# A change to a kernel

A Trainium2 kernel in raw Bass. Each change is traced through the code before it is run; then its result is given, and at the end why.

## The inputs

From the reference program:

~~~python
kernel_name = 'mk_xattn_ffn_d1_seqx_r2_62bb82'
~~~

The reference program's inputs, by name, type and shape:

~~~text
x: float32 [2, 2048, 512]
ctx_1024: float32 [2, 128, 512]
L0_xattn_Wq: float32 [512, 512]
L0_xattn_Wkv: float32 [512, 1024]
L0_ffn_w_gate: float32 [1536, 512]
L0_ffn_w_up: float32 [1536, 512]
L0_ffn_w_down: float32 [512, 1536]
~~~

## The kernel

This version passes the check below. Parts that the changes do not touch are left out, as marked.

~~~python
from contextlib import ExitStack
import concourse.bass as bass
from concourse import mybir
P = 128
B, S, D = 2, 2048, 512
KV = 128
I = 1536
T = B * S
EPS = 1e-5
QMAX = 32767.0
TINY = 1e-12
BLK = 32
NG = T // 512
TI = 4
KC = D // P
OC = I // P
UPG = OC // 2
NU = NG * UPG
GPB = NG // B
UW = 1024
NBLK = OC * D // BLK
SCALE = float(D) ** -0.5
ROUND = 12582912.0
PV_LAG = TI + 3
X2_LAG = PV_LAG + 1
H_LAG = X2_LAG + TI + 3
W_SLOT = NG * TI + 4
WTOP = 2048.0
# ... lines 29 to 31 left out
U16 = mybir.dt.uint16
I32 = mybir.dt.int32
ALU = mybir.AluOpType
ACT = mybir.ActivationFunctionType
AX = mybir.AxisListType
RMAX = bass.bass_isa.ReduceOp.max
def need(eng, sem, value):
    if isinstance(value, int) and value <= 0:
        return
    eng.wait_ge(sem, value)
def build(nc, x, ctx_in, wq_in, wkv_in, wg_in, wu_in, wd_in, out):
    x_v = x.rearrange("b (p j i) d -> b j p (i d)", p=P, j=GPB, i=TI)
    out_v = out.rearrange("b (p j i) d -> b j p (i d)", p=P, j=GPB, i=TI)
    gate_d = nc.dram_tensor("gate_park", [NU, P, UW], F32).ap()
    up_d = nc.dram_tensor("up_park", [NU, P, UW], F32).ap()
    x2_d = nc.dram_tensor("x2_park", [NG, P, TI * D], F32).ap()
    wd_d = nc.dram_tensor("wdown_park", [P, 12288], F16).ap()
    with ExitStack() as stack:
        def sem(name):
            return stack.enter_context(nc.semaphore(name))
        big = stack.enter_context(nc.sbuf_tensor("big", [P, 51200], F32))
        small = stack.enter_context(nc.sbuf_tensor("small", [P, 1840], F32))
        ps = stack.enter_context(nc.psum_tensor("ps", [P, 8, 512], F32))
        def part(start, words):
            return big[:, start:start + words]
        def cut(start, words):
            return small[:, start:start + words]
        X = part(0, 16384).rearrange("p (g i d) -> p g i d", g=NG, i=TI)
        XT = part(0, 16384).bitcast(F16).rearrange("p (g l k t) -> p g l k t", g=NG, l=2, k=KC)
        OT = part(0, 12288).bitcast(F16).rearrange("p (s l c t) -> p s l c t", s=2, l=2, c=OC)
        ring6 = part(12288, 4096).rearrange("p (s w) -> p s w", s=4)
# ... lines 63 to 65 left out
        HT = part(HT0, 16384).rearrange("p (g k t) -> p g k t", g=NG, k=KC)
# ... lines 67 to 69 left out
        KT = part(HT0 + 6144, 1024).rearrange("p (k s) -> p k s", k=KC)
# ... lines 71 to 76 left out
        WG = part(32768, 6144).bitcast(F16).rearrange("p (l k o) -> p l k o", l=2, k=KC)
        WN = part(38912, 6144)
        U0 = 45056
        WU = part(U0, 6144).bitcast(F16).rearrange("p (l k o) -> p l k o", l=2, k=KC)
        WD = part(U0, 6144).bitcast(F16).rearrange("p (l c n) -> p l c n", l=2, c=OC)
        M = part(U0, 1024).rearrange("p (k b s) -> p k b s", k=KC, b=B)
        V = part(U0 + 1024, 1024).rearrange("p (b d) -> p b d", b=B)
# ... lines 84 to 88 left out
        Q = part(HT0, 24576).bitcast(I16).rearrange("p (u w) -> p u w", u=NU)
        up_out = part(40960, 2048).rearrange("p (s w) -> p s w", s=2)
        AHEAD = 4
# ... lines 92 to 94 left out
        def gate_in(j, late):
            return sweep_own[:, j] if j < 2 else (sweep_late if late else sweep_early)[:, j - 2]
# ... lines 97 to 115 left out
        bmax = cut(544, 192)
# ... lines 117 to 120 left out
        aq = cut(0, 1024).bitcast(I16).rearrange("p (s w) -> p s w", s=2)
        sigq = cut(1024, 512).bitcast(U16)
# ... lines 123 to 125 left out
        scol = cut(1640, 2)
# ... lines 127 to 131 left out
        col = {n: sc[:, k:k + 1] for k, n in enumerate(names)}
        x_ld = [sem(f"x_ld{g}") for g in range(NG)]
        ctx_ld, wq_ld, wk_ld, wv_ld = sem("ctx_ld"), sem("wq_ld"), sem("wk_ld"), sem("wv_ld")
        wn_ld = [sem(f"wn_ld{m}") for m in range(3)]
        consts = sem("consts")
        pro_mm, pro_ev, pro_c = sem("pro_mm"), sem("pro_ev"), sem("pro_c")
        ve1_d, rs1_d = sem("ve1_d"), sem("rs1_d")
# ... lines 139 to 142 left out
                                                           ("bn1_d", "mv1_d", "negm_d", "ssq_d", "ve2_d", "rs2_d", "h2_d"))
        ht_mm, ht_ev, hcol_d, x2_st = sem("ht_mm"), sem("ht_ev"), sem("hcol_d"), sem("x2_st")
        w_blk, w_inv, w_rnd, w_deq = sem("w_blk"), sem("w_inv"), sem("w_rnd"), sem("w_deq")
        wt_mm, wt_hi, wt_lo, wd_st, wd_ld = sem("wt_mm"), sem("wt_hi"), sem("wt_lo"), sem("wd_st"), sem("wd_ld")
        link = sem("link")
        col_max, col_all = sem("col_max"), sem("col_all")
        xinv_d, hq_d, hhi_d, hlo_d = sem("xinv_d"), sem("hq_d"), sem("hhi_d"), sem("hlo_d")
        g_mm, g_ev, g_mx = sem("g_mm"), sem("g_ev"), sem("g_mx")
        g_st = [sem("g_st0"), sem("g_st1")]
        u_mm, u_ev, u_mx = sem("u_mm"), sem("u_ev"), sem("u_mx")
        u_st = [sem("u_st0"), sem("u_st1")]
        g_ld = [sem(f"g_ld{j}") for j in range(6)]
        sinv_d, gs_d, si_d = sem("sinv_d"), sem("gs_d"), sem("si_d")
        ginv_d, q_d, aq_d, sig_d, r_d, a_mx, b_d = (sem(n) for n in
                                                  ("ginv_d", "q_d", "aq_d", "sig_d", "r_d", "a_mx", "b_d"))
        uinv_d, au_d, ag_d, pu_d, po_d, o_mx = (sem(n) for n in ("uinv_d", "au_d", "ag_d", "pu_d", "po_d", "o_mx"))
        r5_ld = [sem(f"r5_ld{s}") for s in range(6)]
        r6_ld = [sem(f"r6_ld{s}") for s in range(4)]
# ... lines 161 to 165 left out
        def batch(g):
            return g // GPB
        @block.sync
        def _(sp):
# ... lines 170 to 172 left out
            for g in range(NG):
                sp.dma_start(X[:, g].rearrange("p i d -> p (i d)"), x_v[g // GPB, g % GPB]).then_inc(x_ld[g], 16)
                if g == 0:
                    sp.dma_start(wkv[:, :, D:2 * D],
                                 wkv_in.rearrange("(k p) n -> p k n", p=P)[:, :, D:2 * D]).then_inc(wv_ld, 16)
                if g == 2:
                    sp.dma_start(WN.rearrange("p (c d) -> p c d", c=OC),
                                 wg_in.rearrange("(c p) d -> p c d", p=P)).then_inc(wn_ld[0], 16)
            with nc.sync.Fori(0, NG) as g:
                sp.wait_ge(x2_d_s, TI * g + TI)
                sp.dma_start(x2_d[g], X[:, g].rearrange("p i d -> p (i d)")).then_inc(x2_st, 16)
            sp.wait_ge(wt_lo, OC)
            sp.dma_start(WN.rearrange("p (c d) -> p c d", c=OC),
                         wu_in.rearrange("(c p) d -> p c d", p=P)).then_inc(wn_ld[1], 16)
            def park_gate(g):
                for n in range(UPG):
                    sp.wait_ge(g_ev, g * UPG + n + 1)
                    sp.dma_start(gate_d[g * UPG + n], gate_out[:, n % 2]).then_inc(g_st[n % 2], 16)
            with nc.sync.Fori(0, 4) as g:
                park_gate(g)
            sp.wait_ge(wt_lo, 2 * OC)
            sp.dma_start(WN.rearrange("p (h n) -> p h n", h=KC),
                         wd_in.rearrange("(h p) n -> p h n", p=P)).then_inc(wn_ld[2], 16)
            with nc.sync.Fori(4, NG) as g:
                park_gate(g)
            sp.wait_ge(wt_lo, 3 * OC)
            sp.dma_start(wd_d, wd_prep.rearrange("p l c n -> p (l c n)")).then_inc(wd_st, 16)
            for s in range(2):
                sp.wait_ge(g_st[s], 16 * NU // 2)
            def fetch_gate(v, j, late):
                need(sp, a_mx, v - 5)
                sp.dma_start(gate_in(j, late), gate_d[v]).then_inc(g_ld[j], 16)
            def park_up(n, s):
                sp.wait_ge(u_ev, n + 1)
                sp.dma_start(up_d[n], up_out[:, s]).then_inc(u_st[s], 16)
            def group_a(g, last_late):
                for n in range(UPG):
                    park_up(g * UPG + n, n % 2)
                    for k in (2 * n + AHEAD, 2 * n + AHEAD + 1):
                        fetch_gate(12 * g + k, k % 6, last_late and k >= 12)
# ... lines 213 to 225 left out
            with nc.sync.Fori(4, 6) as g:
                for n in range(UPG):
                    park_up(g * UPG + n, n % 2)
            sp.wait_ge(u_mm, 6 * UPG)
            for k in range(6):
                sp.dma_start(ring5[:, k], up_d[k]).then_inc(r5_ld[k], 16)
            with nc.sync.Fori(6, NG) as g:
                for n in range(UPG):
                    park_up(g * UPG + n, n % 2)
            sp.wait_ge(wd_st, 16)
            sp.wait_ge(u_mm, NU)
            sp.dma_start(WD.rearrange("p l c n -> p (l c n)"), wd_d).then_inc(wd_ld, 16)
            for s in range(4):
                sp.dma_start(ring6[:, s], up_d[s]).then_inc(r6_ld[s], 16)
            for s in range(2):
                sp.wait_ge(u_st[s], 16 * NU // 2)
            with nc.sync.Fori(1, NU // 6) as t:
                for s in range(6):
                    sp.wait_ge(o_mx, 6 * t + s - 5)
                    sp.dma_start(ring5[:, s], up_d[6 * t + s]).then_inc(r5_ld[s], 16)
            sp.wait_ge(x2_st, 16 * NG)
            sp.wait_ge(o_mx, NU)
            def fetch_x2(g, r):
                sp.dma_start(x2_in[:, r], x2_d[g, :, r * UW:(r + 1) * UW]).then_inc(x2_ld[r], 16)
            def store_out(b, j, g, r):
                sp.wait_ge(fin_d, 2 * g + r + 1)
                sp.dma_start(out_v[b, j, :, r * UW:(r + 1) * UW], x2_in[:, r]).then_inc(out_st[r], 16)
            def fetch_up(n, s):
                sp.wait_ge(uq_d, n - 3)
                sp.dma_start(ring6[:, s], up_d[n]).then_inc(r6_ld[s], 16)
            for r in range(2):
                fetch_x2(0, r)
# ... lines 258 to 287 left out
        def _(pool):
# ... lines 289 to 294 left out
            pool.wait_ge(consts, 4)
            def rstd1(g):
                r = rs1[:, TI * g:TI * g + TI]
                pool.wait_ge(ve1_d, g + 1)
                nc.gpsimd.tensor_tensor(r, ve1[:, TI * g:TI * g + TI], half[:, TI * g:TI * g + TI],
                                        ALU.pow).then_inc(rs1_d, 1)
                pool.wait_ge(rs1_d, 2 * g + 1)
                nc.gpsimd.tensor_scalar(r, r, SCALE, 1.0, ALU.mult, ALU.mult).then_inc(rs1_d, 1)
            for g in range(3):
                rstd1(g)
            def all_max(k, src, dst):
                pool.wait_ge(col_max, k + 1)
                nc.gpsimd.partition_all_reduce(col[dst], col[src], P, RMAX).then_inc(col_all, 1)
            def quant_weights(at, blocks, base):
                w = WN[:, bass.ds(at * blocks * BLK, blocks * BLK)]
                wb = w.rearrange("p (n e) -> p n e", e=BLK)
                inv = binv[:, bass.ds(at * blocks, blocks)].unsqueeze(2).to_broadcast([P, blocks, BLK])
                scl = bscl[:, bass.ds(at * blocks, blocks)].unsqueeze(2).to_broadcast([P, blocks, BLK])
                nc.gpsimd.tensor_tensor(wb, wb, inv, ALU.mult).then_inc(w_inv, 1)
                pool.wait_ge(w_inv, base + at + 1)
                nc.gpsimd.tensor_scalar(w, w, ROUND, 1.0, ALU.add, ALU.mult).then_inc(w_rnd, 1)
                pool.wait_ge(w_rnd, 2 * base + 2 * at + 1)
                nc.gpsimd.tensor_scalar(w, w, -ROUND, 1.0, ALU.add, ALU.mult).then_inc(w_rnd, 1)
                pool.wait_ge(w_rnd, 2 * base + 2 * at + 2)
                nc.gpsimd.tensor_tensor(wb, wb, scl, ALU.mult).then_inc(w_deq, 1)
            def normalise(g):
                c = bass.ds(TI * g, TI)
                pool.wait_ge(ve2_d, g + 1)
                nc.gpsimd.tensor_tensor(rs2[:, c], ve[:, c], half[:, c], ALU.pow).then_inc(rs2_d, 1)
                pool.wait_ge(rs2_d, g + 1)
                for i in range(TI):
                    need(pool, ht_mm, TI * g + i - 3)
                    nc.gpsimd.tensor_scalar(h2[:, i], X[:, g, i], negm[:, bass.ds(TI * g + i, 1)],
                                            rs2[:, bass.ds(TI * g + i, 1)], ALU.add, ALU.mult).then_inc(h2_d, 1)
            all_max(0, "wmx0", "wall0")
            pool.wait_ge(w_blk, 1)
            for at in range(3):
                quant_weights(at, NBLK // 8, 0)
            rstd1(3)
            for g in range(NG):
# ... lines 335 to 351 left out
            def gate_int(v):
                pool.wait_ge(g_ld[v % 6], 16 * (v // 6) + 16)
                if v >= 40:
                    pool.wait_ge(a_mx, 36)
                nc.gpsimd.tensor_scalar(Q[:, v], gate_in(v % 6, v >= 36), col["ginv"], 1.0,
                                        ALU.mult, ALU.mult).then_inc(q_d, 1)
# ... lines 358 to 379 left out
        def _(pe):
            def turn(dst, src):
                return nc.tensor.transpose(dst, src, ident)
# ... lines 383 to 402 left out
            def value(b):
                for k in range(KC):
                    mm = nc.tensor.matmul(ps[:, 4 + b], ctxT[:, k, b], wkv[:, k, D:2 * D],
                                          start=(k == 0), stop=(k == KC - 1))
                mm.then_inc(pro_mm, 1)
# ... lines 408 to 423 left out
            NT = NG * TI
            def turn_x(n):
                need(pe, xt_ev, n - 1)
                for k in range(KC):
                    mm = turn(ps[:, n % 2, k * P:(k + 1) * P], X[:, n // TI, n % TI, k * P:(k + 1) * P])
                mm.then_inc(xt_mm, 1)
            def scores(n):
                g, i = n // TI, n % TI
                if i == 0:
                    need(pe, exp_d, TI * (g - 1))
                pe.wait_ge(xt_ev, n + 1)
                for k in range(KC):
                    mm = nc.tensor.matmul(ps[:, 2 + g % 2, i * P:(i + 1) * P], xTs[:, n % 2, k], M[:, k, batch(g)],
                                          start=(k == 0), stop=(k == KC - 1))
                mm.then_inc(sc_mm, 1)
            def turn_p(g):
                need(pe, pt_ev, g)
                for i in range(TI):
                    pe.wait_ge(exp_d, TI * g + i + 1)
                    mm = turn(ps[:, 4, i * P:(i + 1) * P], Pe[:, i])
                mm.then_inc(pt_mm, 1)
            def attend(n):
                pe.wait_ge(pt_ev, n // TI + 1)
                need(pe, x2_d_s, n - 1)
                nc.tensor.matmul(ps[:, 5 + n % 2], PTs[:, n % TI], V[:, batch(n // TI)],
                                 start=True, stop=True).then_inc(av_mm, 1)
            def turn_h(n):
                need(pe, ht_ev, n)
                pe.wait_ge(h2_d, n + 1)
                for k in range(KC):
                    mm = turn(ps[:, 7, k * P:(k + 1) * P], h2[:, n % 4, k * P:(k + 1) * P])
                mm.then_inc(ht_mm, 1)
            def turn_weights(m, c, bank, gap):
                if c == 0:
                    pe.wait_ge(w_deq, 8 + m)
                if c >= gap:
                    pe.wait_ge(wt_lo, m * OC + c - gap + 1)
                for k in range(KC):
                    at = k * I + c * P if m == 2 else c * D + k * P
                    mm = turn(ps[:, bank, k * P:(k + 1) * P], WN[:, at:at + P])
                mm.then_inc(wt_mm, 1)
# ... lines 465 to 484 left out
            def unit(w, g, n, done):
                for j in range(2):
                    o = (2 * n + j) * P
                    for k in range(KC):
                        for a, b in ((0, 0), (1, 0), (0, 1)):
                            mm = nc.tensor.matmul(ps[:, 2 * (n % 2) + j], w[:, a, k, o:o + P], XT[:, g, b, k],
                                                  start=(k == 0 and a + b == 0), stop=(k == KC - 1 and b == 1))
                mm.then_inc(done, 1)
            def product(w, g, mm_sem, ev_sem, turned=None):
                for n in range(UPG):
                    need(pe, ev_sem, g * UPG + n - 1)
                    unit(w, g, n, mm_sem)
                    if turned is not None:
                        for c in (2 * n, 2 * n + 1):
                            turn_weights(turned, c, 4 + c % 4, 4)
            def gate(g, turned=None):
                pe.wait_ge(hlo_d, g + KC)
                product(WG, g, g_mm, g_ev, turned)
            pe.wait_ge(wt_lo, OC)
            gate(0)
            with nc.tensor.Fori(1, 3) as g:
                gate(g)
            gate(3, 1)
            with nc.tensor.Fori(4, 7) as g:
                gate(g)
            gate(7, 2)
            pe.wait_ge(wt_lo, 2 * OC)
            pe.wait_ge(g_ev, NU)
            product(WU, 0, u_mm, u_ev)
            with nc.tensor.Fori(1, NG) as g:
                product(WU, g, u_mm, u_ev)
            def down(g, s):
                need(pe, fin_d, 2 * g - 2)
                for n in range(UPG):
                    pe.wait_ge(olo_d, g * UPG + n + 1)
                    for i in range(TI):
                        for c in (2 * n, 2 * n + 1):
                            for a, b in ((0, 0), (0, 1), (1, 0)):
                                mm = nc.tensor.matmul(ps[:, 4 * s + i], OT[:, s, a, c, i * P:(i + 1) * P], WD[:, b, c],
                                                      start=(c == 0 and a + b == 0), stop=(c == OC - 1 and a == 1))
                        if n == UPG - 1 and i % 2:
                            mm.then_inc(dn_mm, 1)
            pe.wait_ge(wd_ld, 16)
            pe.wait_ge(u_ev, NU)
            down(0, 0)
            down(1, 1)
# ... lines 531 to 534 left out
        def _(act):
            def copy(dst, src):
                return nc.scalar.activation(dst, src, ACT.Copy)
            for b in range(B):
# ... lines 539 to 553 left out
            NT = NG * TI
            def take_xT(n):
                act.wait_ge(xt_mm, n + 1)
                need(act, sc_mm, n - 1)
                copy(xTs[:, n % 2], ps[:, n % 2].rearrange("p (k t) -> p k t", k=KC)).then_inc(xt_ev, 1)
            def exps(n):
                g, i = n // TI, n % TI
                act.wait_ge(nmax_d, g + 1)
                need(act, pt_mm, g)
                nc.scalar.activation(Pe[:, i], ps[:, 2 + g % 2, i * P:(i + 1) * P], ACT.Exp, bias=nmax[:, n:n + 1],
                                     scale=rs1[:, n:n + 1], accum_out=rsum[:, n:n + 1]).then_inc(exp_d, 1)
            def take_pT(g):
                act.wait_ge(pt_mm, g + 1)
                need(act, av_mm, TI * g)
                copy(PTs, ps[:, 4].rearrange("p (i t) -> p i t", i=TI)).then_inc(pt_ev, 1)
            def spread(n):
                act.wait_ge(negm_d, n + 1)
                need(act, ssq_d, n)
                nc.scalar.activation(squares, X[:, n // TI, n % TI], ACT.Square, bias=negm[:, n:n + 1],
                                     accum_out=ssq[:, n:n + 1]).then_inc(ssq_d, 1)
            def take_hT(n):
                act.wait_ge(ht_mm, n + 1)
                t = (n % TI) * P
                copy(HT[:, n // TI, :, t:t + P], ps[:, 7].rearrange("p (k t) -> p k t", k=KC)).then_inc(ht_ev, 1)
            def weights_hi(m, c, bank):
                act.wait_ge(wt_mm, m * OC + c + 1)
                src = ps[:, bank]
                if m == 2:
                    dst = wd_prep[:, 0, c]
                else:
                    dst = (WG, WU)[m][:, 0, :, c * P:(c + 1) * P]
                    src = src.rearrange("p (k o) -> p k o", k=KC)
                copy(dst, src).then_inc(wt_hi, 1)
# ... lines 587 to 608 left out
            def h_int(g):
                need(act, hlo_d, g + KC - 2 if g > 1 else 0)
                nc.scalar.activation(hq[:, g % 2], HT[:, g].rearrange("p k t -> p (k t)"), ACT.Copy,
                                     scale=col["xinv"]).then_inc(hq_d, 1)
            h_int(1)
            def take_gate(g, turned=None):
                for n in range(UPG):
                    act.wait_ge(g_mm, g * UPG + n + 1)
                    need(act, g_mx, g * UPG + n - 1)
                    if not (isinstance(g, int) and g == 0 and n < 2):
                        act.wait_ge(g_st[n % 2], 16 * (g * (UPG // 2) + n // 2))
                    copy(gate_out[:, n % 2], ps[:, 2 * (n % 2):2 * (n % 2) + 2].rearrange("p b w -> p (b w)")).then_inc(g_ev, 1)
                    if isinstance(g, int) and g == 0 and n + 2 < NG:
                        h_int(n + 2)
                    if turned is not None:
                        for c in (2 * n, 2 * n + 1):
                            weights_hi(turned, c, 4 + c % 4)
            take_gate(0)
            with nc.scalar.Fori(1, 3) as g:
                take_gate(g)
            take_gate(3, 1)
            with nc.scalar.Fori(4, 7) as g:
                take_gate(g)
            take_gate(7, 2)
            def take_up(n, s, first):
                act.wait_ge(u_mm, n + 1)
                if not first:
                    act.wait_ge(u_mx, n - 1)
                    act.wait_ge(u_st[s], 8 * (n - s))
                copy(up_out[:, s], ps[:, 2 * s:2 * s + 2].rearrange("p b w -> p (b w)")).then_inc(u_ev, 1)
            def sweep_a(g, k, late):
                v = 12 * g + k
                act.wait_ge(g_ld[k % 6], 32 * g + 16 * (k // 6) + 16)
                need(act, a_mx, v - 1)
                nc.scalar.activation(aq[:, k % 2], gate_in(k % 6, late), ACT.Abs, scale=col["ginv"]).then_inc(aq_d, 1)
            def sigmoid(g, k, late):
                v = 12 * g + k
                act.wait_ge(q_d, v + 1)
                act.wait_ge(aq_d, v + 1)
                nc.scalar.activation(gate_in(k % 6, late), Q[:, v], ACT.Sigmoid, scale=col["gsc"]).then_inc(sig_d, 1)
            def sweep_b(g, k):
                v = 12 * (g - 4) + k
                if isinstance(g, int) and g == 4 and k < 6:
                    act.wait_ge(a_mx, NU - 5 + k)
                else:
                    act.wait_ge(b_d, v - 5)
                nc.scalar.activation(gate_in(k % 6, True), Q[:, v], ACT.Sigmoid, scale=col["gsc"]).then_inc(sig_d, 1)
            def group_a(g, late=False):
                for n in range(UPG):
                    sweep_a(g, 2 * n, late)
                    sigmoid(g, 2 * n, late)
                    take_up(g * UPG + n + 1, (n + 1) % 2, isinstance(g, int) and g == 0 and n < 1)
                    sweep_a(g, 2 * n + 1, late)
                    sigmoid(g, 2 * n + 1, late)
            def group_b(g):
                for n in range(UPG):
                    sweep_b(g, 2 * n)
                    if not (isinstance(g, int) and g * UPG + n == NU - 1):
                        take_up(g * UPG + n + 1, (n + 1) % 2, False)
                    sweep_b(g, 2 * n + 1)
            act.wait_ge(wt_lo, 3 * OC)
            take_up(0, 0, True)
            act.wait_ge(ginv_d, 1)
            group_a(0)
            with nc.scalar.Fori(1, 3) as g:
                group_a(g)
            group_a(3, True)
            group_b(4)
            with nc.scalar.Fori(5, NG - 1) as g:
                group_b(g)
            group_b(NG - 1)
            act.wait_ge(uinv_d, 1)
            act.wait_ge(b_d, NU)
            for s in range(2):
                act.wait_ge(u_st[s], 16 * NU // 2)
            def magnitudes(t, k):
                s = k % 6
                n = 12 * t + k
                act.wait_ge(r5_ld[s], 16 * (2 * t + k // 6) + 16)
                need(act, o_mx, n - 3)
                nc.scalar.activation(qa5[:, k % 4], ring5[:, s], ACT.Abs, scale=col["uinv"]).then_inc(au_d, 1)
                nc.scalar.activation(qb5[:, k % 4], Q[:, n], ACT.Abs).then_inc(ag_d, 1)
# ... lines 691 to 697 left out
            def up_int(t, k):
                s = k % 4
                n = 12 * t + k
                act.wait_ge(r6_ld[s], 16 * (3 * t + k // 4) + 16)
                need(act, oq_d, n - 1)
                nc.scalar.activation(qa[:, k % 2], ring6[:, s], ACT.Copy, scale=col["uinv"]).then_inc(uq_d, 1)
# ... lines 704 to 710 left out
        def _(dve):
            count = [0]
            def linked(ins):
                count[0] += 1
                ins.then_inc(link, 1)
                dve.wait_ge(link, count[0])
            def scalar2(dst, src, s1, s2, op0=ALU.mult, op1=ALU.mult):
                linked(nc.vector.tensor_scalar(dst, src, s1, s2, op0, op1))
            linked(nc.vector.memset(scol, 0.0))
            linked(nc.vector.memset(ocol, 0.0))
            def block_scales(m):
                dve.wait_ge(wn_ld[m], 16)
                linked(nc.vector.tensor_reduce(bmax, WN.rearrange("p (n e) -> p n e", e=BLK), AX.X, ALU.max,
                                               apply_absolute_value=True))
                scalar2(bscl, bmax, 1.0 / 7.0, TINY, ALU.mult, ALU.max)
                linked(nc.vector.reciprocal(binv, bscl))
                nc.vector.tensor_reduce(col[f"wmx{m}"], bscl, AX.X, ALU.max).then_inc(col_max, 1)
            def common_scale(m, k):
                dve.wait_ge(col_all, k + 1)
                linked(nc.vector.tensor_scalar(col["rpw"].bitcast(I32), col[f"wall{m}"].bitcast(I32), 0x7F800000, None,
                                               ALU.bitwise_and))
                scalar2(col[f"pw{m}"], col["rpw"], 1.0 / WTOP, 1.0)
                linked(nc.vector.reciprocal(col["rpw"], col[f"pw{m}"]))
                nc.vector.tensor_scalar(bscl, bscl, col["rpw"], None, ALU.mult).then_inc(w_blk, 1)
            NT = NG * TI
            def stats1(n):
                if n % TI == 0:
                    dve.wait_ge(x_ld[n // TI], 16)
                nc.vector.bn_stats(bn[:, n], X[:, n // TI, n % TI]).then_inc(bn1_d, 1)
            def var1(g):
                dve.wait_ge(bn1_d, TI * g + TI)
                for i in range(TI):
                    nc.vector.bn_aggr(mv[:, i], bn[:, TI * g + i]).then_inc(mv1_d, 1)
                dve.wait_ge(mv1_d, TI * g + TI)
                nc.vector.tensor_scalar(ve1[:, TI * g:TI * g + TI], mv[:, 0:TI, 1], EPS, None,
                                        ALU.add).then_inc(ve1_d, 1)
            def score_max(g):
                c = slice(TI * g, TI * g + TI)
                dve.wait_ge(sc_mm, TI * g + TI)
                nc.vector.tensor_reduce(smax[:, c], ps[:, 2 + g % 2].rearrange("p (i s) -> p i s", i=TI), AX.X,
                                        ALU.max).then_inc(smax_d, 1)
                dve.wait_ge(smax_d, g + 1)
                dve.wait_ge(rs1_d, 2 * g + 2)
                nc.vector.scalar_tensor_tensor(nmax[:, c], smax[:, c], -1.0, rs1[:, c], ALU.mult,
                                               ALU.mult).then_inc(nmax_d, 1)
            def residual(n):
                g, i = n // TI, n % TI
                if i == 0:
                    dve.wait_ge(exp_d, TI * g + TI)
                    nc.vector.reciprocal(rinv[:, n:n + TI], rsum[:, n:n + TI]).then_inc(rinv_d, 1)
                    dve.wait_ge(rinv_d, g + 1)
                dve.wait_ge(av_mm, n + 1)
                nc.vector.scalar_tensor_tensor(X[:, g, i], ps[:, 5 + n % 2], rinv[:, n:n + 1], X[:, g, i],
                                               ALU.mult, ALU.add, accum_out=xsum[:, n:n + 1]).then_inc(x2_d_s, 1)
            def mean2(n):
                dve.wait_ge(x2_d_s, n + 1)
                nc.vector.tensor_scalar(negm[:, n:n + 1], xsum[:, n:n + 1], -1.0 / D, None, ALU.mult).then_inc(negm_d, 1)
            def var2(g):
                c = slice(TI * g, TI * g + TI)
                dve.wait_ge(ssq_d, TI * g + TI)
                nc.vector.tensor_scalar(ve[:, c], ssq[:, c], 1.0 / D, EPS, ALU.mult, ALU.add).then_inc(ve2_d, 1)
            def h_max(n):
                dve.wait_ge(ht_ev, n + 1)
                t = (n % TI) * P
                nc.vector.tensor_reduce(hcol[:, n:n + 1], HT[:, n // TI, :, t:t + P], AX.XY, ALU.max,
                                        apply_absolute_value=True).then_inc(hcol_d, 1)
            def weights_lo(m, c, bank):
                dve.wait_ge(wt_hi, m * OC + c + 1)
                src = ps[:, bank]
                if m == 2:
                    hi, lo = wd_prep[:, 0, c], wd_prep[:, 1, c]
                else:
                    hi, lo = ((WG, WU)[m][:, l, :, c * P:(c + 1) * P] for l in range(2))
                    src = src.rearrange("p (k o) -> p k o", k=KC)
                nc.vector.tensor_tensor(lo, src, hi, ALU.subtract).then_inc(wt_lo, 1)
            for n in range(2 * TI):
                stats1(n)
                if n % TI == TI - 1:
                    var1(n // TI)
            dve.wait_ge(pro_mm, 13)
            dve.wait_ge(pro_ev, 11)
            for k in range(KC):
# ... lines 793 to 795 left out
            for n in range(NT + H_LAG + 3):
# ... lines 797 to 805 left out
                    mean2(n - X2_LAG)
                if n % TI == 1 and X2_LAG + TI < n <= NT + X2_LAG + 1:
                    var2((n - 1 - X2_LAG) // TI - 1)
                if n == 3:
                    block_scales(0)
                    common_scale(0, 0)
                if H_LAG + 1 < n <= NT + H_LAG + 1:
                    h_max(n - H_LAG - 2)
                if W_SLOT + 1 < n <= W_SLOT + OC + 1:
                    weights_lo(0, n - W_SLOT - 2, (n - 2) % 4)
            def quant_scale(scale, inv, tmp, rec, whole, factor):
                scalar2(col[tmp], col[whole], factor, 1.0 / QMAX)
                scalar2(col[scale], col[tmp], TINY, None, ALU.max, ALU.bypass)
                linked(nc.vector.reciprocal(col[rec], col[scale]))
                return nc.vector.tensor_scalar(col[inv], col[rec], factor, None, ALU.mult)
# ... lines 821 to 831 left out
            def split_h(g):
                hi, lo = (XT[:, g, l].rearrange("p k t -> p (k t)") for l in range(2))
                dve.wait_ge(hq_d, g + KC)
                nc.vector.tensor_copy(hi, hq[:, g % 2]).then_inc(hhi_d, 1)
                dve.wait_ge(hhi_d, g + KC)
                nc.vector.tensor_tensor(lo, hq[:, g % 2], hi, ALU.subtract).then_inc(hlo_d, 1)
            split_h(1)
            scalar2(col["fg"], col["xs"], col["pw0"], 1.0)
            def gate_max(g, turned=None):
                for n in range(UPG):
                    dve.wait_ge(g_ev, g * UPG + n + 1)
                    nc.vector.tensor_reduce(gcol[:, bass.ds(g * UPG + n, 1)], gate_out[:, n % 2], AX.X, ALU.max,
                                            apply_absolute_value=True).then_inc(g_mx, 1)
                    if isinstance(g, int) and g == 0 and n + 2 < NG:
                        split_h(n + 2)
                    if turned is not None:
                        for c in (2 * n, 2 * n + 1):
                            weights_lo(turned, c, 4 + c % 4)
            gate_max(0)
            block_scales(1)
            common_scale(1, 2)
            with nc.vector.Fori(1, 3) as g:
                gate_max(g)
            gate_max(3, 1)
            gate_max(4)
            block_scales(2)
            common_scale(2, 3)
            with nc.vector.Fori(5, 7) as g:
                gate_max(g)
            gate_max(7, 2)
            dve.wait_ge(g_mx, NU)
            nc.vector.tensor_reduce(col["gmx"], gcol, AX.X, ALU.max).then_inc(col_max, 1)
            dve.wait_ge(col_all, 5)
            quant_scale("gsc", "ginv", "gt", "grc", "gall", col["fg"]).then_inc(ginv_d, 1)
            scalar2(col["fu"], col["xs"], col["pw1"], 1.0)
            def up_max(n, s):
                dve.wait_ge(u_ev, n + 1)
                nc.vector.tensor_reduce(ucol[:, bass.ds(n, 1)], up_out[:, s], AX.X, ALU.max,
                                        apply_absolute_value=True).then_inc(u_mx, 1)
            def round_sig(v, j, late, base):
                dve.wait_ge(sig_d, base + v + 1)
                need(dve, a_mx if base == 0 else b_d, v)
                nc.vector.tensor_scalar(sigq, gate_in(j, late), 65536.0, 65535.0, ALU.mult, ALU.min).then_inc(r_d, 1)
            def act_max(v, j, late):
                dve.wait_ge(aq_d, v + 1)
                dve.wait_ge(r_d, v + 1)
                s = j % 2
                nc.vector.tensor_tensor_reduce(gate_in(j, late), aq[:, s], sigq, 1.0, scol[:, s:s + 1], ALU.mult, ALU.max,
                                               scol[:, s:s + 1]).then_inc(a_mx, 1)
            def act_int(m):
                v = 2 * m
                dve.wait_ge(r_d, NU + m + 1)
                nc.vector.scalar_tensor_tensor(Q[:, v], Q[:, v], col["sinv"], sigq, ALU.mult, ALU.mult).then_inc(b_d, 1)
            def act_int_odd(m, j, s):
                v = 2 * m + 1
                dve.wait_ge(gs_d, m + 1)
                dve.wait_ge(si_d, m + 1)
                nc.vector.scalar_tensor_tensor(Q[:, v], gate_in(j, True).bitcast(I32), 65535.0, gate_s[:, s],
                                               ALU.min, ALU.mult).then_inc(b_d, 1)
            def slot_a(n):
                v = 2 * n
                round_sig(v, v % 6, v >= 36, 0)
                up_max(n, n % 2)
                act_max(v, v % 6, v >= 36)
                round_sig(v + 1, (v + 1) % 6, v >= 36, 0)
                act_max(v + 1, (v + 1) % 6, v >= 36)
            def group_b(g):
                for n in range(UPG):
                    v = 12 * (g - 4) + 2 * n
                    round_sig(v, 2 * n % 6, True, NU)
                    up_max(g * UPG + n, n % 2)
                    act_int(6 * (g - 4) + n)
                    act_int_odd(6 * (g - 4) + n, (2 * n + 1) % 6, n % 2)
            for n in range(NU // 2):
                slot_a(n)
            dve.wait_ge(a_mx, NU)
            nc.vector.tensor_reduce(col["smx"], scol, AX.X, ALU.max).then_inc(col_max, 1)
            scalar2(col["su"], col["gsc"], 1.0 / 65536.0, 1.0)
            dve.wait_ge(col_all, 6)
            quant_scale("ssc", "sinv", "st", "src", "sall", col["su"]).then_inc(sinv_d, 1)
            dve.wait_ge(sinv_d, 1)
            group_b(4)
            with nc.vector.Fori(5, NG) as g:
                group_b(g)
            dve.wait_ge(u_mx, NU)
            nc.vector.tensor_reduce(col["umx"], ucol, AX.X, ALU.max).then_inc(col_max, 1)
            dve.wait_ge(col_all, 7)
            quant_scale("usc", "uinv", "ut", "urc", "uall", col["fu"]).then_inc(uinv_d, 1)
# ... lines 920 to 958 left out
            def finish(g, s):
                for r in range(2):
                    dve.wait_ge(dn_mm, 2 * g + r + 1)
                    dve.wait_ge(x2_ld[r], 16 * g + 16)
                    nc.vector.scalar_tensor_tensor(x2_in[:, r], ps[:, 4 * s + 2 * r:4 * s + 2 * r + 2].rearrange("p b w -> p (b w)"),
                                                   col["fin"], x2_in[:, r], ALU.mult, ALU.add).then_inc(fin_d, 1)
# ... lines 965 to 977 left out
_INS = ['x', 'ctx_1024', 'L0_xattn_Wq', 'L0_xattn_Wkv', 'L0_ffn_w_gate', 'L0_ffn_w_up', 'L0_ffn_w_down']
_OUTS = [((B, S, D), 'float32')]
def kernel(**inputs):
# ... lines 981 to 986 left out
    for name in _INS:
        a = _np.ascontiguousarray(inputs[name])
        arrays[f"in_{name}_dram"] = a
        args.append(nc.dram_tensor(f"in_{name}_dram", a.shape, _mybir.dt.from_np(a.dtype), kind="ExternalInput").ap())
    for i, (shape, dtype) in enumerate(_OUTS):
        dt = _mybir.dt.from_np(_np.dtype(dtype))
        args.append(nc.dram_tensor(f"out_{i}_dram", shape, dt, kind="ExternalOutput").ap())
# ... lines 994 to 998 left out
~~~

## The check

Each version is built for the chip and then run in the instruction-level simulator with its race detector on. The run must end, and the outputs must be finite and agree with the reference within bounds. A version can fail by a data race, a semaphore race, a deadlock, NaN or inf, wrong values, a read of memory that it has not written, or a refusal by the build. The simulator fills memory that was never written with NaN and refuses most reads of bytes that still belong to an earlier tile.

## Change 1, to the kernel above

~~~diff
--- before.py
+++ after.py
@@ -132,7 +132,8 @@
         col = {n: sc[:, k:k + 1] for k, n in enumerate(names)}
         x_ld = [sem(f"x_ld{g}") for g in range(NG)]
         ctx_ld, wq_ld, wk_ld, wv_ld = sem("ctx_ld"), sem("wq_ld"), sem("wk_ld"), sem("wv_ld")
-        wn_ld = [sem(f"wn_ld{m}") for m in range(3)]
+        wg_ld = [sem("wg_ld0"), sem("wg_ld1")]
+        wn_ld = {m: sem(f"wn_ld{m}") for m in (1, 2)}
         consts = sem("consts")
         pro_mm, pro_ev, pro_c = sem("pro_mm"), sem("pro_ev"), sem("pro_c")
         ve1_d, rs1_d = sem("ve1_d"), sem("rs1_d")
@@ -143,7 +144,8 @@
                                                            ("bn1_d", "mv1_d", "negm_d", "ssq_d", "ve2_d", "rs2_d", "h2_d"))
         ht_mm, ht_ev, hcol_d, x2_st = sem("ht_mm"), sem("ht_ev"), sem("hcol_d"), sem("x2_st")
         w_blk, w_inv, w_rnd, w_deq = sem("w_blk"), sem("w_inv"), sem("w_rnd"), sem("w_deq")
-        wt_mm, wt_hi, wt_lo, wd_st, wd_ld = sem("wt_mm"), sem("wt_hi"), sem("wt_lo"), sem("wd_st"), sem("wd_ld")
+        wt_mm, wt_hi, wt_lo, wd_st = sem("wt_mm"), sem("wt_hi"), sem("wt_lo"), sem("wd_st")
+        wd_ld = [sem("wd_ld0"), sem("wd_ld1")]
         link = sem("link")
         col_max, col_all = sem("col_max"), sem("col_all")
         xinv_d, hq_d, hhi_d, hlo_d = sem("xinv_d"), sem("hq_d"), sem("hhi_d"), sem("hlo_d")
@@ -175,9 +177,10 @@
                 if g == 0:
                     sp.dma_start(wkv[:, :, D:2 * D],
                                  wkv_in.rearrange("(k p) n -> p k n", p=P)[:, :, D:2 * D]).then_inc(wv_ld, 16)
-                if g == 2:
-                    sp.dma_start(WN.rearrange("p (c d) -> p c d", c=OC),
-                                 wg_in.rearrange("(c p) d -> p c d", p=P)).then_inc(wn_ld[0], 16)
+                if g < 2:
+                    c = slice(g * OC // 2, (g + 1) * OC // 2)
+                    sp.dma_start(WN.rearrange("p (c d) -> p c d", c=OC)[:, c],
+                                 wg_in.rearrange("(c p) d -> p c d", p=P)[:, c]).then_inc(wg_ld[g], 16)
             with nc.sync.Fori(0, NG) as g:
                 sp.wait_ge(x2_d_s, TI * g + TI)
                 sp.dma_start(x2_d[g], X[:, g].rearrange("p i d -> p (i d)")).then_inc(x2_st, 16)
@@ -193,10 +196,11 @@
             sp.wait_ge(wt_lo, 2 * OC)
             sp.dma_start(WN.rearrange("p (h n) -> p h n", h=KC),
                          wd_in.rearrange("(h p) n -> p h n", p=P)).then_inc(wn_ld[2], 16)
-            with nc.sync.Fori(4, NG) as g:
+            with nc.sync.Fori(4, NG - 1) as g:
                 park_gate(g)
             sp.wait_ge(wt_lo, 3 * OC)
             sp.dma_start(wd_d, wd_prep.rearrange("p l c n -> p (l c n)")).then_inc(wd_st, 16)
+            park_gate(NG - 1)
             for s in range(2):
                 sp.wait_ge(g_st[s], 16 * NU // 2)
             def fetch_gate(v, j, late):
@@ -232,17 +236,20 @@
             with nc.sync.Fori(6, NG) as g:
                 for n in range(UPG):
                     park_up(g * UPG + n, n % 2)
-            sp.wait_ge(wd_st, 16)
-            sp.wait_ge(u_mm, NU)
-            sp.dma_start(WD.rearrange("p l c n -> p (l c n)"), wd_d).then_inc(wd_ld, 16)
-            for s in range(4):
-                sp.dma_start(ring6[:, s], up_d[s]).then_inc(r6_ld[s], 16)
             for s in range(2):
                 sp.wait_ge(u_st[s], 16 * NU // 2)
             with nc.sync.Fori(1, NU // 6) as t:
                 for s in range(6):
                     sp.wait_ge(o_mx, 6 * t + s - 5)
                     sp.dma_start(ring5[:, s], up_d[6 * t + s]).then_inc(r5_ld[s], 16)
+            sp.wait_ge(wd_st, 16)
+            sp.wait_ge(u_mm, NU)
+            wd_v = wd_d.rearrange("p (l c n) -> p l c n", l=2, c=OC)
+            for r in range(2):
+                for s in (2 * r, 2 * r + 1):
+                    sp.dma_start(ring6[:, s], up_d[s]).then_inc(r6_ld[s], 16)
+                c = slice(r * OC // 2, (r + 1) * OC // 2)
+                sp.dma_start(WD[:, :, c], wd_v[:, :, c]).then_inc(wd_ld[r], 16)
             sp.wait_ge(x2_st, 16 * NG)
             sp.wait_ge(o_mx, NU)
             def fetch_x2(g, r):
@@ -300,7 +307,7 @@
                                         ALU.pow).then_inc(rs1_d, 1)
                 pool.wait_ge(rs1_d, 2 * g + 1)
                 nc.gpsimd.tensor_scalar(r, r, SCALE, 1.0, ALU.mult, ALU.mult).then_inc(rs1_d, 1)
-            for g in range(3):
+            for g in range(2):
                 rstd1(g)
             def all_max(k, src, dst):
                 pool.wait_ge(col_max, k + 1)
@@ -328,7 +335,9 @@
                                             rs2[:, bass.ds(TI * g + i, 1)], ALU.add, ALU.mult).then_inc(h2_d, 1)
             all_max(0, "wmx0", "wall0")
             pool.wait_ge(w_blk, 1)
-            for at in range(3):
+            quant_weights(0, NBLK // 8, 0)
+            rstd1(2)
+            for at in (1, 2):
                 quant_weights(at, NBLK // 8, 0)
             rstd1(3)
             for g in range(NG):
@@ -505,9 +514,10 @@
             with nc.tensor.Fori(1, 3) as g:
                 gate(g)
             gate(3, 1)
-            with nc.tensor.Fori(4, 7) as g:
+            with nc.tensor.Fori(4, 6) as g:
                 gate(g)
-            gate(7, 2)
+            gate(6, 2)
+            gate(7)
             pe.wait_ge(wt_lo, 2 * OC)
             pe.wait_ge(g_ev, NU)
             product(WU, 0, u_mm, u_ev)
@@ -516,6 +526,8 @@
             def down(g, s):
                 need(pe, fin_d, 2 * g - 2)
                 for n in range(UPG):
+                    if s == 0 and isinstance(g, int) and 2 * n == OC // 2:
+                        pe.wait_ge(wd_ld[1], 16)
                     pe.wait_ge(olo_d, g * UPG + n + 1)
                     for i in range(TI):
                         for c in (2 * n, 2 * n + 1):
@@ -524,7 +536,7 @@
                                                       start=(c == 0 and a + b == 0), stop=(c == OC - 1 and a == 1))
                         if n == UPG - 1 and i % 2:
                             mm.then_inc(dn_mm, 1)
-            pe.wait_ge(wd_ld, 16)
+            pe.wait_ge(wd_ld[0], 16)
             pe.wait_ge(u_ev, NU)
             down(0, 0)
             down(1, 1)
@@ -627,25 +639,24 @@
             with nc.scalar.Fori(1, 3) as g:
                 take_gate(g)
             take_gate(3, 1)
-            with nc.scalar.Fori(4, 7) as g:
+            with nc.scalar.Fori(4, 6) as g:
                 take_gate(g)
-            take_gate(7, 2)
+            take_gate(6, 2)
+            take_gate(7)
             def take_up(n, s, first):
                 act.wait_ge(u_mm, n + 1)
                 if not first:
                     act.wait_ge(u_mx, n - 1)
                     act.wait_ge(u_st[s], 8 * (n - s))
                 copy(up_out[:, s], ps[:, 2 * s:2 * s + 2].rearrange("p b w -> p (b w)")).then_inc(u_ev, 1)
-            def sweep_a(g, k, late):
-                v = 12 * g + k
-                act.wait_ge(g_ld[k % 6], 32 * g + 16 * (k // 6) + 16)
+            def sweep_a(v):
+                act.wait_ge(g_ld[v % 6], 16 * (v // 6) + 16)
                 need(act, a_mx, v - 1)
-                nc.scalar.activation(aq[:, k % 2], gate_in(k % 6, late), ACT.Abs, scale=col["ginv"]).then_inc(aq_d, 1)
-            def sigmoid(g, k, late):
-                v = 12 * g + k
+                nc.scalar.activation(aq[:, v % 2], gate_in(v % 6, v >= 36), ACT.Abs, scale=col["ginv"]).then_inc(aq_d, 1)
+            def sigmoid(v):
                 act.wait_ge(q_d, v + 1)
                 act.wait_ge(aq_d, v + 1)
-                nc.scalar.activation(gate_in(k % 6, late), Q[:, v], ACT.Sigmoid, scale=col["gsc"]).then_inc(sig_d, 1)
+                nc.scalar.activation(gate_in(v % 6, v >= 36), Q[:, v], ACT.Sigmoid, scale=col["gsc"]).then_inc(sig_d, 1)
             def sweep_b(g, k):
                 v = 12 * (g - 4) + k
                 if isinstance(g, int) and g == 4 and k < 6:
@@ -653,30 +664,26 @@
                 else:
                     act.wait_ge(b_d, v - 5)
                 nc.scalar.activation(gate_in(k % 6, True), Q[:, v], ACT.Sigmoid, scale=col["gsc"]).then_inc(sig_d, 1)
-            def group_a(g, late=False):
-                for n in range(UPG):
-                    sweep_a(g, 2 * n, late)
-                    sigmoid(g, 2 * n, late)
-                    take_up(g * UPG + n + 1, (n + 1) % 2, isinstance(g, int) and g == 0 and n < 1)
-                    sweep_a(g, 2 * n + 1, late)
-                    sigmoid(g, 2 * n + 1, late)
             def group_b(g):
                 for n in range(UPG):
                     sweep_b(g, 2 * n)
-                    if not (isinstance(g, int) and g * UPG + n == NU - 1):
-                        take_up(g * UPG + n + 1, (n + 1) % 2, False)
                     sweep_b(g, 2 * n + 1)
+                    if not (isinstance(g, int) and g == 4 and n == 0):
+                        take_up(g * UPG + n, n % 2, False)
             act.wait_ge(wt_lo, 3 * OC)
             take_up(0, 0, True)
             act.wait_ge(ginv_d, 1)
-            group_a(0)
-            with nc.scalar.Fori(1, 3) as g:
-                group_a(g)
-            group_a(3, True)
+            sweep_a(0)
+            for n in range(NU // 2):
+                sigmoid(2 * n)
+                sweep_a(2 * n + 1)
+                take_up(n + 1, (n + 1) % 2, n == 0)
+                sigmoid(2 * n + 1)
+                if n < NU // 2 - 1:
+                    sweep_a(2 * n + 2)
             group_b(4)
-            with nc.scalar.Fori(5, NG - 1) as g:
+            with nc.scalar.Fori(5, NG) as g:
                 group_b(g)
-            group_b(NG - 1)
             act.wait_ge(uinv_d, 1)
             act.wait_ge(b_d, NU)
             for s in range(2):
@@ -718,10 +725,13 @@
                 linked(nc.vector.tensor_scalar(dst, src, s1, s2, op0, op1))
             linked(nc.vector.memset(scol, 0.0))
             linked(nc.vector.memset(ocol, 0.0))
+            def block_max(at, parts, ready):
+                n = NBLK // parts
+                dve.wait_ge(ready, 16)
+                return nc.vector.tensor_reduce(bmax[:, at * n:(at + 1) * n],
+                                               WN[:, at * n * BLK:(at + 1) * n * BLK].rearrange("p (n e) -> p n e", e=BLK),
+                                               AX.X, ALU.max, apply_absolute_value=True)
             def block_scales(m):
-                dve.wait_ge(wn_ld[m], 16)
-                linked(nc.vector.tensor_reduce(bmax, WN.rearrange("p (n e) -> p n e", e=BLK), AX.X, ALU.max,
-                                               apply_absolute_value=True))
                 scalar2(bscl, bmax, 1.0 / 7.0, TINY, ALU.mult, ALU.max)
                 linked(nc.vector.reciprocal(binv, bscl))
                 nc.vector.tensor_reduce(col[f"wmx{m}"], bscl, AX.X, ALU.max).then_inc(col_max, 1)
@@ -783,10 +793,11 @@
                     hi, lo = ((WG, WU)[m][:, l, :, c * P:(c + 1) * P] for l in range(2))
                     src = src.rearrange("p (k o) -> p k o", k=KC)
                 nc.vector.tensor_tensor(lo, src, hi, ALU.subtract).then_inc(wt_lo, 1)
-            for n in range(2 * TI):
-                stats1(n)
-                if n % TI == TI - 1:
-                    var1(n // TI)
+            for g in range(2):
+                for i in range(TI):
+                    stats1(TI * g + i)
+                var1(g)
+                linked(block_max(g, 2, wg_ld[g]))
             dve.wait_ge(pro_mm, 13)
             dve.wait_ge(pro_ev, 11)
             for k in range(KC):
@@ -806,8 +817,9 @@
                     mean2(n - X2_LAG)
                 if n % TI == 1 and X2_LAG + TI < n <= NT + X2_LAG + 1:
                     var2((n - 1 - X2_LAG) // TI - 1)
-                if n == 3:
+                if n == 0:
                     block_scales(0)
+                if n == 1:
                     common_scale(0, 0)
                 if H_LAG + 1 < n <= NT + H_LAG + 1:
                     h_max(n - H_LAG - 2)
@@ -848,17 +860,19 @@
                         for c in (2 * n, 2 * n + 1):
                             weights_lo(turned, c, 4 + c % 4)
             gate_max(0)
+            linked(block_max(0, 1, wn_ld[1]))
             block_scales(1)
             common_scale(1, 2)
             with nc.vector.Fori(1, 3) as g:
                 gate_max(g)
             gate_max(3, 1)
             gate_max(4)
+            linked(block_max(0, 1, wn_ld[2]))
             block_scales(2)
             common_scale(2, 3)
-            with nc.vector.Fori(5, 7) as g:
-                gate_max(g)
-            gate_max(7, 2)
+            gate_max(5)
+            gate_max(6, 2)
+            gate_max(7)
             dve.wait_ge(g_mx, NU)
             nc.vector.tensor_reduce(col["gmx"], gcol, AX.X, ALU.max).then_inc(col_max, 1)
             dve.wait_ge(col_all, 5)
@@ -868,16 +882,23 @@
                 dve.wait_ge(u_ev, n + 1)
                 nc.vector.tensor_reduce(ucol[:, bass.ds(n, 1)], up_out[:, s], AX.X, ALU.max,
                                         apply_absolute_value=True).then_inc(u_mx, 1)
-            def round_sig(v, j, late, base):
-                dve.wait_ge(sig_d, base + v + 1)
-                need(dve, a_mx if base == 0 else b_d, v)
-                nc.vector.tensor_scalar(sigq, gate_in(j, late), 65536.0, 65535.0, ALU.mult, ALU.min).then_inc(r_d, 1)
-            def act_max(v, j, late):
+            def round_sig(dst, src):
+                nc.vector.tensor_scalar(dst, src, 65536.0, 65535.0, ALU.mult, ALU.min).then_inc(r_d, 1)
+            def sig_int(v):
+                n = v // 2
+                if v % 2 == 0 or n < UPG:
+                    return sigq
+                return part((0, 0, 3072, 4096)[n // UPG], 512).bitcast(U16)
+            def round_a(v):
+                dve.wait_ge(sig_d, v + 1)
+                need(dve, a_mx, v - 1 if v > 12 else v)
+                round_sig(sig_int(v), gate_in(v % 6, v >= 36))
+            def act_max(v):
                 dve.wait_ge(aq_d, v + 1)
                 dve.wait_ge(r_d, v + 1)
-                s = j % 2
-                nc.vector.tensor_tensor_reduce(gate_in(j, late), aq[:, s], sigq, 1.0, scol[:, s:s + 1], ALU.mult, ALU.max,
-                                               scol[:, s:s + 1]).then_inc(a_mx, 1)
+                s = v % 2
+                nc.vector.tensor_tensor_reduce(gate_in(v % 6, v >= 36), aq[:, s], sig_int(v), 1.0, scol[:, s:s + 1],
+                                               ALU.mult, ALU.max, scol[:, s:s + 1]).then_inc(a_mx, 1)
             def act_int(m):
                 v = 2 * m
                 dve.wait_ge(r_d, NU + m + 1)
@@ -888,22 +909,26 @@
                 dve.wait_ge(si_d, m + 1)
                 nc.vector.scalar_tensor_tensor(Q[:, v], gate_in(j, True).bitcast(I32), 65535.0, gate_s[:, s],
                                                ALU.min, ALU.mult).then_inc(b_d, 1)
-            def slot_a(n):
-                v = 2 * n
-                round_sig(v, v % 6, v >= 36, 0)
-                up_max(n, n % 2)
-                act_max(v, v % 6, v >= 36)
-                round_sig(v + 1, (v + 1) % 6, v >= 36, 0)
-                act_max(v + 1, (v + 1) % 6, v >= 36)
             def group_b(g):
                 for n in range(UPG):
                     v = 12 * (g - 4) + 2 * n
-                    round_sig(v, 2 * n % 6, True, NU)
-                    up_max(g * UPG + n, n % 2)
+                    dve.wait_ge(sig_d, NU + v + 1)
+                    need(dve, b_d, v - 1)
+                    round_sig(sigq, gate_in(2 * n % 6, True))
+                    if not (isinstance(g, int) and g == 4 and n == 0):
+                        up_max(g * UPG + n - 1, (n - 1) % 2)
                     act_int(6 * (g - 4) + n)
                     act_int_odd(6 * (g - 4) + n, (2 * n + 1) % 6, n % 2)
             for n in range(NU // 2):
-                slot_a(n)
+                round_a(2 * n)
+                up_max(n, n % 2)
+                if n < UPG:
+                    act_max(2 * n)
+                    round_a(2 * n + 1)
+                else:
+                    round_a(2 * n + 1)
+                    act_max(2 * n)
+                act_max(2 * n + 1)
             dve.wait_ge(a_mx, NU)
             nc.vector.tensor_reduce(col["smx"], scol, AX.X, ALU.max).then_inc(col_max, 1)
             scalar2(col["su"], col["gsc"], 1.0 / 65536.0, 1.0)
@@ -913,6 +938,7 @@
             group_b(4)
             with nc.vector.Fori(5, NG) as g:
                 group_b(g)
+            up_max(NU - 1, 1)
             dve.wait_ge(u_mx, NU)
             nc.vector.tensor_reduce(col["umx"], ucol, AX.X, ALU.max).then_inc(col_max, 1)
             dve.wait_ge(col_all, 7)
~~~

### Trace

1. The hunks, in order.
 - Semaphores: `wn_ld[0]` becomes `wg_ld[0..1]`, `wn_ld` becomes a dict {1, 2}, and `wd_ld` a list of two.
 - SP start: the w_gate load is split in halves, issued after x0 and x1.
 - SP gate parks: `park_gate(7)` moves behind the `wd_prep` store.
 - SP tail: the ring6 and WD loads move behind the ring5 loop; WD comes in two halves.
 - Pool: `rstd1(2)` moves behind `all_max(0)`, the `w_blk` wait and the first weight piece.
 - PE, ACT and DVE: weight 2 is turned in group 6, not 7. `down` waits for `wd_ld[1]` at n = 3.
 - ACT: `sweep_a` and `sigmoid` are reordered and unrolled; `take_up` shifts in `group_b`.
 - DVE: `block_max` is separate; block scales move to n = 0 and n = 1. Odd `sig_int` uses words 0, 3072 and 4096 of `big`; `up_max` shifts.

2. w_gate halves. `c` is 0..6, then 6..12, of 512 words: WN words 0..3071 and 3072..6143. `block_max(g, 2, ...)` has n = 96 and reads `WN[:, 0:3072]`, then `WN[:, 3072:6144]`, into `bmax` 0..95 and 96..191. Each half has its own semaphore and the wait is for 16, the full count. `linked` then waits before `scalar2(bscl, bmax, ...)`. For m = 1 and 2, parts = 1 covers all 192 blocks after `wn_ld[m]`. Could a `bn` buffer share words with `bmax` (small 544..735)? The definition of `bn` is left out, so that stays open: `stats1(4..7)` now run between the two halves.

3. Does DVE at n = 1 wait on a Pool that waits on DVE? `common_scale(0, 0)` waits `col_all` 1. Pool before that needs `rstd1(0)` and `rstd1(1)`, hence `ve1_d` 2, which both `var1` calls gave before the loop, and `col_max` 1, from n = 0. Then `w_blk` 1 comes from n = 1. `rstd1(2)` waits `ve1_d` 3, from a later DVE slot; by then DVE is past n = 1. `score_max(2)` waits `rs1_d` 6, reached after one weight piece that needs nothing more of DVE. With `range(3)` kept this would have been a cycle; `for g in range(2):` closes it.

4. Weight 2 in group 6. PE turn c = 0 waits `w_deq` 10. Its load is issued after `wt_lo` 24 (end of `gate_max(3, 1)`), DVE takes the scales after `gate_max(4)`, and Pool quantises. ACT's `take_gate(4)` at n = 0 needs `g_st[0]` 192, that is 12 stores, groups 0..3, parked before SP waits. SP parks 4..6, then waits `wt_lo` 36, which DVE reaches in `gate_max(6, 2)`; nothing in group 6 needs a park of group 7. `take_gate(7)` at n = 0 needs `g_st[0]` 336 = 21 stores, all of groups 0..6; n = 2 needs the first park of group 7, issued after the `wd_prep` store. All three engines use group 6, banks 4..7, while `unit` uses 0..3. The place of `wd_prep` is left out; it cannot be WG, since weight 2 formerly turned while group 7 still read WG.

5. SP tail. ring6 (12288..16383) is XT of groups 6 and 7; `sp.wait_ge(u_mm, NU)` still precedes it, and WD over WU too. The ring5 loop's last wait is `o_mx` 42 (t = 7, s = 5), which needs only ring5 data on the printed lines. `up_d[0..3]` is now read after the full `u_st` waits. WD halves: `wd_v[:, :, c]` is [128, 2, 6, 512] on both sides. PE reads c = 0..5 after `wd_ld[0]` and c = 6 at n = 3, where `2 * n == OC // 2` is 6 == 6 in `down(0, 0)`. Later calls follow it on PE. No starvation: SP has no wait between the halves.

6. `sweep_a` and `sigmoid`. `16 * (v // 6) + 16` equals the old `32 * g + 16 * (k // 6) + 16`. ACT at n: `sigmoid(2n)`, `sweep_a(2n+1)` (a_mx 2n), `take_up(n+1)`, `sigmoid(2n+1)`, `sweep_a(2n+2)` (a_mx 2n+1). For n = 6, `sweep_a(14)` needs `act_max(12)`, which on DVE stands behind `round_a(13)`, which needs `sigmoid(13)`, issued before it. No cycle. For n = 0, `sweep_a(2)` needs a_mx 1: `round_a(0)`, `up_max(0)` and `act_max(0)` are all fed. `aq[v % 2]` is overwritten after a_mx v - 1, so its reader `act_max(v-2)` is finished. SP's `fetch_gate(2n+5)` waits a_mx 2n, from DVE slot n - 1, whose inputs are fetched already.

7. Weaker wait in `round_a`: v - 1 for v > 12. `sigq` at v = 14 was last read by `act_max(12)`, a_mx 13 = v - 1. At v = 12 the wait is 12, covering `act_max(11)`. At v = 13 the buffer is word 0, new. At v = 15, a_mx 14 covers `act_max(13)`. The running maximum `scol[:, s]` is read back by `act_max(v)`; the Trainium skill's Vector engine page says a same-engine read after write is not safe without a semaphore. Its writer is `act_max(v-2)`, a_mx v - 1, waited in `round_a(v)` just before. `act_max(2n)` waits `r_d` 2n+1, which its own round gives.

8. The new bytes in `big`. XT group g holds words 2048g..2048g+2047. Word 0 (group 0) is first written by `round_a(13)`, after `up_max(6)` waited `u_ev` 7, so `u_mm` 7, past all six units of group 0. Word 3072 (group 1) at v = 25 follows `u_ev` 13; word 4096 (group 2) at v = 37 follows `u_ev` 19. All closed against PE.
 Against `sweep_late`: its place is left out. If it is words 0..4095, v = 38 waits a_mx 33, past `act_max(23)`, the last reader of word 0; v = 40 fills 2048..3071; v = 41 fills 3072..4095 after a_mx 36, exactly past `act_max(35)`; word 4096 lies outside. That fits the numbers chosen.
 Against ring5 loads: these wait `u_mm` 36, whose unit waits `u_ev` 34, so ACT is past `sweep_b(4, 5)` with a_mx 48. Ordered after `act_max(47)`.

9. `group_b` and the up units. `take_up`: 0, then 1..24 in the unrolled loop, then 25 at (4, 1) up to 47 at (7, 5): each once. `up_max`: 0..23, then 24 at (4, 1), 29 at (5, 0) with slot -1 % 2 = 1 and 29 odd, 46 at (7, 5), and finally `up_max(NU - 1, 1)`. `take_up(25)` needs `u_mx` 24, given by slot 23, and `u_st[1]` 192 = twelve odd stores. `take_up(30)` needs `u_mx` 29, `up_max(28)` at (4, 5), in the slot before. `up_max(29)` needs `take_up(29)`, the ACT slot before. No cycle.
 `need(dve, b_d, v - 1)`: at v = 2, b_d 1 is `act_int(0)`, the reader of `sigq`. `act_int_odd` does not read `sigq`. `sweep_b` overwrites slot k after b_d v - 5, past the reader of v - 6.

10. Weighing. No certain fault appears on the printed lines. The riskiest new access is the odd sigmoid buffer in XT words; `dve.wait_ge(u_ev, n + 1)` in `up_max(n, n % 2)` closes it against PE, and the a_mx waits of `fetch_gate` against the late slots. What remains is aliasing in unprinted buffer definitions (`bn`, `wd_prep`, `sweep_late`), where a race or wrong values would appear. The forecast is a pass.

Verdict before the run: it passes the check (chance of passing: 86 in 100).

### Result

The version passed the check.

## Why change 1 passed

A near version failed with a data race:

~~~text
RaceCondition: Single-core race (core 0)
WRITE(small) without proper synchronization with prior op READ(small) which is DVE instruction #390, but this WRITE is only synchronized with DVE instructions through #389.
[cut]
~~~

From that version to this one:

~~~diff
--- before.py
+++ after.py
@@ -892,5 +892,5 @@
             def round_a(v):
                 dve.wait_ge(sig_d, v + 1)
-                need(dve, a_mx, v - 1 if v >= 12 else v)
+                need(dve, a_mx, v - 1 if v > 12 else v)
                 round_sig(sig_int(v), gate_in(v % 6, v >= 36))
             def act_max(v):
~~~

The place most likely to break is the reuse of `sigq`, the uint16 scratch in `small`. `sig_int(v)` returns `sigq` for every even v and for every v up to 11; odd v from 13 on use words of `big`. The previous reader of `sigq` is therefore `act_max(v-1)` for v = 1 to 12 and `act_max(v-2)` for even v from 14. Since `act_max(u)` brings `a_mx` to u + 1, the writer must wait for v up to v = 12, and for v - 1 afterwards. `need(dve, a_mx, v - 1 if v > 12 else v)` does exactly that.

The near version's `v >= 12` made `round_a(12)` wait for 11, which covers `act_max(10)` but not `act_max(11)`. The message reports a write to `small` against a DVE read, #390, with synchronization only through #389. It names no buffer; likely #390 is `act_max(11)` and #389 is `round_a(11)`, already covered by the wait for `r_d` 12.

From slot 6 on, `round_a(2 * n + 1)` precedes `act_max(2 * n)`, so an odd round waiting for v would never be released (not run). The rule comes from the code and the message: a DVE write needs a wait or an explicit drain covering the last DVE read of those bytes. Whether the near version would go wrong on a chip is not run.

The trace in hindsight. The forecast was right. Step 7 decided it: it separates v = 12, whose wait of 12 covers `act_max(11)`, from v = 14, whose wait of 13 covers `act_max(12)`, and the near version fails on that boundary. Step 3's cycle with `range(3)` kept rests on where the left-out loop calls `var1(2)`; it is not run. Step 8's layout for `sweep_late` is a guess, and step 5's claim about `o_mx` 42 leans on the left-out code that raises `o_mx`. The pass settles the doubts about `bn` beside `bmax`, the place of `wd_prep`, and `sweep_late` beside the new words of `big`, as far as the simulator checks them.

To carry over. When a scratch buffer changes from one shared copy to alternating copies part-way through an unrolled sequence, find the last reader at the first use after the switch, and check that the wait threshold changes one use later where that reader is still the immediate predecessor.
